# A change to a kernel

A Trainium2 kernel in raw Bass. Each change is traced through the code before it is run; then its result is given, and at the end why.

## The inputs

From the reference program:

~~~python
kernel_name = 'mk_gnn_ffn_d1_gnn_r8_6fe119'
~~~

The reference program's inputs, by name, type and shape:

~~~text
x: float32 [6250, 256]
src: int32 [200000]
dst: int32 [200000]
edge_attr_2: float32 [200000, 2]
L0_gnn_W_forward: float32 [64, 256]
L0_gnn_W_reverse: float32 [64, 256]
L0_gnn_attn_forward: float32 [1, 4, 64]
L0_ffn_gate_w: float32 [256, 16]
L0_ffn_gate_b: float32 [16]
L0_ffn_w1: float32 [16, 256, 512]
L0_ffn_b1: float32 [16, 512]
L0_ffn_w2: float32 [16, 512, 256]
L0_ffn_b2: float32 [16, 256]
L0_ffn_gamma: float32 [256]
L0_ffn_beta: float32 [256]
~~~

## The kernel

This version passes the check below. Parts that the changes do not touch are left out, as marked.

~~~python
from contextlib import ExitStack
import concourse.bass as bass
from concourse import mybir
F32 = mybir.dt.float32
BF16 = mybir.dt.bfloat16
F32R = mybir.dt.float32r
I32 = mybir.dt.int32
U32 = mybir.dt.uint32
ALU = mybir.AluOpType
ACT = mybir.ActivationFunctionType
AX = mybir.AxisListType
ds = bass.ds
P = 128
N = 6250
D = 256
HD = 64
HEADS = 4
NT = -(-N // P)
NP = NT * P
LAST = N - (NT - 1) * P
U = 7
NG = NT // U
TRIPLE = 3
PARTS = [0, 3] + list(range(6, NT, 6)) + [NT]
NPART = len(PARTS) - 1
assert all(p % TRIPLE == 0 for p in PARTS[:-1])
MOST = max(b - a for a, b in zip(PARTS, PARTS[1:]))
assert NG * U == NT and NG % 2 == 1
EDGES = 200000
K = 16
CHUNK = K * P
RING = 2
EARLY = 1
EARLY_SETS = 8
NCH = -(-EDGES // (CHUNK * RING)) * RING
NIT = NCH // RING
W = 16
WSH = 4
UPC = 8
KU = K // UPC
NU = NCH * UPC
UB = NU // 7
FILL = 2
HOT = 2 * FILL
# ... lines 45 to 55 stand in the diff
COLS = HD + HEADS
ROW = 2 * COLS
NCB = NCH // 2
assert NCB <= P and UB <= P and UB * 7 == NU
# ... lines 60 to 65 left out
assert LEAST >= 6 and NT == 2 * (LEAST - 4) + NT % (LEAST - 4)
NJ = (2 * N + E * (P - 1)) // P + 1
# ... lines 68 to 70 left out
assert LISTED < NG and (2 * LISTED * U * P - E * (P - 1)) // P >= FIRST
# ... lines 72 to 79 left out
def after(eng, sem, count):
    if isinstance(count, int) and count <= 0:
        return
    eng.wait_ge(sem, count)
def settle(eng, turns):
    eng.sem_inc(turns, 1)
# ... lines 86 to 105 left out
def build(nc, x, edge, src_hot, src_hot_t, dst, attr, w_fwd, w_rev, w_fwd_t, w_rev_t, attn_t, gate_w, gate_b,
          w1, b1, w2, b2, gamma, beta, out):
    table = nc.dram_tensor("node_table", (NP, ROW), F32).ap()
    keys = nc.dram_tensor("hot_keys", (HOT + NF, P), F32).ap()
    dispatched = nc.dram_tensor("dispatched", (SLOTS, XROW), F32).ap()
    expert_rows = nc.dram_tensor("expert_rows", (2 * NP, D), F32).ap()
    with ExitStack() as whole:
        def tensors(ctx):
            def sb(name, shape, dt=F32):
                return ctx.enter_context(nc.sbuf_tensor(name, shape, dt))
            def ps(name, shape, dt=F32):
                return ctx.enter_context(nc.psum_tensor(name, shape, dt))
            def sem(name):
                return ctx.enter_context(nc.semaphore(name))
            return sb, ps, sem
        sb, _, sem = tensors(whole)
# ... lines 122 to 143 left out
        hot_rows = sem("one_hot_rows_summed")
# ... lines 145 to 148 left out
        with ExitStack() as graph:
# ... lines 150 to 155 left out
            earlier = gsb("earlier", [P, P], BF16)
# ... lines 157 to 164 left out
            with ExitStack() as nodes:
                node_sb, _, _ = tensors(nodes)
                token_rows = node_sb("token_rows", [P, NT, D])
# ... lines 168 to 170 left out
def stage_edges(nc, tensors, g):
# ... lines 172 to 175 left out
    with ExitStack() as edges:
        esb, _, esem = tensors(edges)
        parts = esb("parts", [P, NT, 2, ROW], F32R)
        assert 2 * ROW >= D
        x_at = NP + W
        assert x_at + NT * D <= HEADS * (NP + W)
        x_rows = g["shared"][:, x_at:x_at + NT * D].rearrange("p (t d) -> p t d", t=NT)
        dst_rel = esb("dst_rel", [P, NCH * K])
        firsts = esb("firsts", [1, NU], I32)
# ... lines 185 to 193 stand in the diff
        s_x, hot_rows, keys = (g[n] for n in ("s_x", "hot_rows", "keys"))
        sources = 2 * NCH * K
        assert 9 * P + 2 * D + sources <= NP + W
        attr_head = g["shared"][:, 9 * P + 2 * D:9 * P + 2 * D + sources].rearrange("p (d c) -> p d c", d=2)
        zeroed = esem("first_sums_zeroed")
        x_zeroed = esem("other_sums_zeroed")
        index = esb("index", [P, RING, 3, K], I32)
        rows = esb("rows", [P, RING, K, ROW])
        chunk_at = 4 * MOST * ROW - EARLY * K * ROW
        assert EARLY_SETS * ROW <= chunk_at and chunk_at + 5 * NCH <= ((RING - EARLY) * K - FILL) * ROW
        index_ready = [esem(f"index_ready{s}") for s in range(RING)]
        gathered = [esem(f"gathered{s}") for s in range(RING)]
        prepared = esem("edges_prepared")
        def gather(pool, s, ks, done):
            for k in ks:
                pool.indirect_dma_start(out=rows[:, s, k, :], out_offset=None, in_=table,
                                        in_offset=bass.IndirectOffsetOnAxis(ap=index[:, s, 0, k:k + 1], axis=0))\
                    .then_inc(done, 16)
        with ExitStack() as ctx:
            sb, ps, sem = tensors(ctx)
            dst_i = dst_rel[:, :].bitcast(I32)
            attn_sb = sb("attn_sb", [HD, HEADS])
            w_all = sb("w_all", [P, KC, ROW])
# ... lines 217 to 224 left out
            spare = g["shared"]
            hot_key = spare[:, 0:3 * P].rearrange("p (b e) -> p b e", b=3)
            hot_late = spare[:, 3 * P:9 * P].rearrange("p (m b e) -> p m b e", m=2, b=3)
# ... lines 228 to 232 left out
            row = [lohi[0:1, 0, :], lohi[0:1, 1, :], behind[0:1, :]]
# ... lines 234 to 245 left out
            s_ident = sem("ident_ready")
# ... lines 247 to 267 left out
            s_init = sem("pool_steps")
            s_hot = sem("one_hot_sources_moved")
            part_of = [max(i for i in range(NPART) if PARTS[i] <= t) for t in range(NT)]
            pairs = -(-NT // 2)
            triples = -(-NT // TRIPLE)
            def pair(q):
                return range(2 * q, min(2 * q + 2, NT))
            def triple(j):
                return range(TRIPLE * j, min(TRIPLE * j + TRIPLE, NT))
            def by_act(j):
                return j % 3 == 2
            def copied(n):
                return (s_tabc[0], n // 3), (s_tabc[1], n - n // 3)
# ... lines 281 to 288 stand in the diff
                a, b = PARTS[i], PARTS[i + 1]
                return dram[a * P:b * P, :].rearrange("(u p) d -> p u d", p=P)
            @block.sync
            def _(sp):
                def load(i):
                    sp.dma_start(x_rows[:, PARTS[i]:PARTS[i + 1], :], rows_of(x, i)).then_inc(s_x[i % 4], 16)
                for d, (nat, tr) in enumerate(((g["w_fwd"], g["w_fwd_t"]), (g["w_rev"], g["w_rev_t"]))):
                    sp.dma_start(w_nat[:, d, :], nat).then_inc(s_w, 16)
                    sp.dma_start(w_all[:, :, d * COLS:d * COLS + HD],
                                 tr.rearrange("(c p) f -> p c f", p=P)).then_inc(s_w, 16)
                sp.dma_start(attn_sb[:, :], g["attn_t"]).then_inc(s_w, 16)
                for i in range(NPART):
                    after(sp, s_x[i % 4], 16 * (i // 4))
                    load(i)
# ... lines 303 to 309 stand in the diff
                sp.dma_start(attr_head, attr).then_inc(s_edge, 16)
                for i in range(NPART):
                    for copies, n in copied_part(i):
# ... lines 313 to 319 stand in the diff
            def _(pool):
                pool.memset(ident[:, :], 0.0).then_inc(s_init, 1)
                pool.wait_ge(s_init, 1)
                pool.affine_select(out=ident[:, :], in_=ident[:, :], compare_op=ALU.not_equal, fill=1.0,
                                   base=0, pattern=[[-1, P]], channel_multiplier=1).then_inc(s_ident, 1)
# ... lines 325 to 330 stand in the diff
                pool.wait_ge(s_hot, 32)
                def clear_x(i):
                    for copies, n in copied_part(i):
# ... lines 334 to 355 stand in the diff
                                       part_of_parts(i, 0).bitcast(F32), ALU.subtract).then_inc(s_init, 1)
                    clear_x(i)
                for i in range(LATE, NPART):
                    clear_x(i)
                for v in range(4):
                    pool.wait_ge(s_stored[v], 16 * ((NPART + 3 - v) // 4))
                pool.wait_ge(s_max, 2 * NPART)
                pool.wait_ge(s_init, parts_done)
                pool.wait_ge(s_low, low_late)
                for s in range(RING):
                    pool.wait_ge(index_ready[s], 16)
                    gather(pool, s, range(KG, K), early_rows)
                for s in range(EARLY + 1):
                    gather(pool, s, range(KG if s < EARLY else EARLY_SETS), gathered[s])
            @block.scalar
            def _(act):
                def copy(q):
                    n = len(pair(q))
                    act.wait_ge(s_xt, q + 1)
                    if q >= 3:
                        act.wait_ge(s_tab, (2 * q - 5) // TRIPLE + 1)
                    act.activation(x_tr[:, q % 3, 0:n, :, :].rearrange("p w c n -> p (w c n)"),
                                   p_xt[:, q % 3, 0:n * D], ACT.Copy).then_inc(s_xtc, 1)
                def table_copy(j):
                    i = part_of[TRIPLE * j]
                    act.wait_ge(s_tab, j + 1)
                    act.wait_ge(s_rstd, i + 1)
                    if i >= 4:
                        act.wait_ge(s_stored[i % 4], 16 * (i // 4))
                        act.wait_ge(s_max, 2 * (i - 3))
                        act.wait_ge(s_init, low_at[i - 4])
                    for t in triple(j):
                        u = t - PARTS[i]
                        m = t % TRIPLE
                        last = act.activation(tab[:, i % 4, u, :], p_tab[:, j % 3, m * ROW:(m + 1) * ROW], ACT.Copy,
                                              scale=rstd[:, i % 4, u:u + 1])
# ... lines 392 to 400 left out
                def high(i):
                    for copies, n in copied_part(i):
                        act.wait_ge(copies, n)
                    act.activation(part_of_parts(i, 0), tab[:, i % 4, 0:PARTS[i + 1] - PARTS[i], :],
                                   ACT.Copy).then_inc(s_part, 1)
# ... lines 406 to 432 left out
                act.wait_ge(s_hot, 48)
# ... lines 434 to 436 left out
            def _(pe):
                pe.wait_ge(s_ident, 1)
# ... lines 439 to 469 left out
                pe.wait_ge(s_ident, 3)
# ... lines 471 to 511 left out
            def _(dve):
# ... lines 513 to 549 left out
                def table_copy(j):
# ... lines 551 to 554 left out
                    if i >= 4:
                        dve.wait_ge(s_stored[i % 4], 16 * (i // 4))
                        dve.wait_ge(s_max, 2 * (i - 3))
                        dve.wait_ge(s_init, low_at[i - 4])
# ... lines 559 to 577 left out
                for i in range(NPART):
                    mine = [j for j in range(PARTS[i] // TRIPLE, -(-PARTS[i + 1] // TRIPLE)) if not by_act(j)]
                    coming = PARTS[i + 3] - PARTS[i + 2] if i + 2 < NPART else 0
# ... lines 581 to 595 left out
                dve.wait_ge(s_max, 2 * NPART)
                dve.tensor_copy(ten[:, 0:8], tab_max[:, :, :].rearrange("p d h -> p (d h)")).then_inc(s_ten, 1)
                for i in range(LATE, NPART):
                    dve.wait_ge(s_part, i + 1)
                    dve.tensor_tensor(part_of_parts(i, 1), tab[:, i % 4, 0:PARTS[i + 1] - PARTS[i], :],
                                      part_of_parts(i, 0).bitcast(F32), ALU.subtract).then_inc(s_low, 1)
# ... lines 602 to 604 left out
                dve.tensor_reduce(lohi[:, 0, :], by_unit, AX.X, ALU.min).then_inc(s_lohi, 1)
                dve.tensor_reduce(lohi[:, 1, :], by_unit, AX.X, ALU.max).then_inc(s_lohi, 1)
# ... lines 607 to 611 left out
                for m, (of, op) in enumerate(((p_xt, ALU.min), (p_tab, ALU.max))):
                    dve.tensor_reduce(lohi_c[0:UB, m, :], of[0:UB, :, :].rearrange("p a (b q) -> p (a b) q", q=P)
                                      [:, 0:7, :], AX.X, op).then_inc(s_lohi, 1)
                dve.wait_ge(s_mp, 2)
                dve.tensor_reduce(ten_max[:, :], p_d[0:10, 0:P], AX.X, ALU.max).then_inc(s_tenc, 1)
                dve.wait_ge(s_mp, 3)
                for m, of in enumerate((p_xt, p_tab)):
                    dve.tensor_copy(row[m][:, 0:4 * UB], of[0:1, 0, 0:4 * UB])
                    dve.tensor_copy(row[m][:, 4 * UB:NU], of[0:1, 1, 0:3 * UB]).then_inc(s_lohi, 1)
                dve.wait_ge(s_lohi, 6)
                by_chunk = [row[m].rearrange("p (c u) -> p c u", u=UPC) for m in range(3)]
                base, most, widest, count, until = (chunk[:, m, :] for m in range(5))
# ... lines 624 to 628 left out
                dve.sem_inc(s_lohi, 1)
# ... lines 630 to 646 left out
                for h, (lo_b, behind_b) in enumerate(((p_a, p_c), (p_b, p_tab[:, 1, :]))):
                    half = slice(h * (NU // 2), (h + 1) * (NU // 2))
                    dve.tensor_tensor(by_unit[:, half, :], by_unit[:, half, :],
                                      lo_b[:, 0:NU // 2].unsqueeze(2).broadcast_to([P, NU // 2, KU]),
                                      ALU.subtract)
# ... lines 652 to 657 left out
                link(dve.tensor_reduce(small[:, 8:9], small[:, 4:8], AX.X, ALU.max))
# ... lines 659 to 661 left out
                dve.wait_ge(s_init, 2)
                dve.tensor_copy(neg_shift[:, :], p_d[:, 2 * P:2 * P + 1]).then_inc(prepared, 1)
        with ExitStack() as ctx:
            sb, ps, sem = tensors(ctx)
            msg = sb("msg", [P, K, MSG])
            hot = sb("hot", [P, K, W], BF16)
            hot_ex = sb("hot_ex", [P, K, HEADS, W])
            raw = sb("raw", [P, K, HEADS])
            score = sb("score", [P, K, HEADS])
            rel_x = sb("rel_x", [P, K])
# ... lines 672 to 687 stand in the diff
            fwd_part = sem("forward_part_ready")
            rev_score = sem("reverse_scores_ready")
            raw_ready = sem("raw_scores_ready")
            msg_ready = sem("messages_ready")
# ... lines 692 to 695 left out
            val_ready = sem("weighted_hot_ready")
            summed = sem("window_summed")
            added = sem("window_added")
            x_hot = sem("extra_hot_ready")
# ... lines 700 to 707 stand in the diff
                for s in range(begun, RING):
                    step(s, s, 0, loaded)
                with eng.Fori(1, NIT - 2) as it:
                    loaded = begin(it)
                    for s in range(RING):
                        step(it * RING + s, s, it, loaded)
                for it in range(NIT - 2, NIT):
                    loaded = begin(it)
                    for s in range(RING):
                        step(it * RING + s, s, it, loaded)
            def final(c):
                return isinstance(c, int) and c == NCH - 1
            def arrived(c, it):
                return 16 * (KG * it + (K_LAST if final(c) else K if whole(it) else KG))
            def whole(it):
                return isinstance(it, int) and it == NIT - 1
            def all_rows(eng, c, s, it):
                eng.wait_ge(gathered[s], arrived(c, it))
                if isinstance(it, int) and it == 0:
                    eng.wait_ge(early_rows, 16 * HOT)
                elif not whole(it):
                    eng.wait_ge(hot_kept, 2 * (fill_of(s, it) + FILL))
            def fill_of(s, it):
                return (it - 1) * HOT + s * FILL
            def coming(s, it, ahead, j):
                t, jt = (s + ahead) % RING, it + (s + ahead) // RING
                if isinstance(jt, int) and not 0 < jt < NIT - 1:
                    return None
                return fill_of(t, jt) + j, t, jt, j
# ... lines 737 to 743 left out
            def sum_units(pe, psum, weighted, units):
                per = K // units
                for k in range(K):
                    u = k // per
                    last = pe.matmul(psum[0:MSG, u * HEADS * W:(u + 1) * HEADS * W], msg[:, k, :],
                                     weighted[:, k, :, :].rearrange("p h w -> p (h w)"),
                                     start=(k % per == 0), stop=(k % per == per - 1))
                return last
            @block.sync
# ... lines 753 to 759 stand in the diff
                    sp.wait_ge(attr_ready, c - RING + 1)
                    sp.dma_start(index[:, s, :, :], edge[c] if isinstance(c, int)
                                 else edge[ds(c, 1)].rearrange("a p m k -> (a p) m k")).then_inc(index_ready[s], 16)
                sp.wait_ge(early_rows, 16 * HOT)
                chunks(sp, lambda it: None, step, RING)
            @block.gpsimd
            def _(pool):
                def step(c, s, it, _):
                    pool.wait_ge(index_ready[s], 16 * (it + 1))
                    after(pool, msg_ready, c - RING + 1)
                    settle(pool, turns)
                    begun = EARLY_SETS if isinstance(c, int) and c == EARLY else 0
                    sets = K_LAST if final(c) else K if whole(it) else KG
# ... lines 773 to 781 left out
                    pool.wait_ge(msg_ready, c)
# ... lines 783 to 785 left out
                chunks(pool, lambda it: None, step, EARLY)
            @block.scalar
            def _(act):
                def step(c, s, it, _):
# ... lines 790 to 810 stand in the diff
                def begin(it):
                    return load_own(pe, extras[:, ds(it * RING, RING)], EXTRA * (MAXWIN + 2))
                def step(c, s, it, loaded):
                    if coming(s, it, 1, 1):
                        fetch(*coming(s, it, 1, 1))
                    pe.wait_ge(msg_ready, c + 1)
                    pe.wait_ge(val_ready, c + 1)
                    after(pe, added, UPC * c)
                    sum_units(pe, p_win[:, :], hot_ex[:, :, :, :], UPC).then_inc(summed, 1)
                    extra_sums(c, loaded[s])
                    if coming(s, it, 2, 0):
                        fetch(*coming(s, it, 2, 0))
                def extra_sums(c, word):
                    with pe.If(word > EXTRA - 1):
                        ahead, = load(pe, before[:, ds(c, 1)], NCH * (MAXWIN + 1))
                        with pe.Fori(0, word >> 13) as j:
                            pe.wait_ge(x_hot, ahead + j + 1)
                            sum_units(pe, p_x, hot_ex[:, :, :, :], 1).then_inc(x_summed, 1)
# ... lines 829 to 844 stand in the diff
                chunks(pe, begin, step)
            @block.vector
            def _(dve):
                def begin(it):
                    return load_own(dve, extras[:, ds(it * RING, RING)], EXTRA * (MAXWIN + 2))
                def first_of(word):
                    return nc.s_assert_within(word & (EXTRA - 1), 0, NP - 1)
                def add_window(psum, node):
                    to = acc[:, :, ds(node, W)]
                    return dve.tensor_tensor(to, to, psum.rearrange("p (h w) -> p h w", h=HEADS), ALU.add)
                def step(c, s, it, loaded):
                    all_rows(dve, c, s, it)
                    dve.wait_ge(attr_ready, c + 1)
                    dve.tensor_tensor(rows[:, s, :, 0:COLS], rows[:, s, :, 0:COLS],
                                      attr_p[:, 0, :].unsqueeze(2).broadcast_to([P, K, COLS]), ALU.mult)\
                       .then_inc(fwd_part, 1)
                    dve.tensor_tensor(p_part[:, :, :], rows[:, s, :, COLS:COLS + HD],
                                      attr_p[:, 1, :].unsqueeze(2).broadcast_to([P, K, HD]), ALU.mult)\
                       .then_inc(rev_part, 1)
# ... lines 864 to 871 stand in the diff
                    dve.tensor_tensor(hot[:, :, :],
                                      dst_rel[:, ds(c * K, K)].unsqueeze(2).broadcast_to([P, K, W]),
                                      iota_p.unsqueeze(1).broadcast_to([P, K, W]), ALU.is_equal)\
                       .then_inc(hot_ready, 1)
                    dve.wait_ge(fwd_part, c + 1)
                    dve.wait_ge(rev_score, c + 1)
                    dve.tensor_tensor(raw[:, :, :], rows[:, s, :, HD:COLS], rev_p, ALU.add).then_inc(raw_ready, 1)
# ... lines 879 to 886 stand in the diff
                    dve.tensor_tensor(run_max[:, 0:real, :], run_max[:, 0:real, :], score[:, 0:real, :], ALU.max)\
                       .then_inc(max_taken, 1)
                    dve.wait_ge(rev_part, c + 1)
                    after(dve, summed, c)
                    dve.tensor_tensor(msg[:, :, 0:HD], rows[:, s, :, 0:HD], p_part[:, :, :], ALU.add)\
                       .then_inc(msg_ready, 1)
                    dve.wait_ge(hot_ready, c + 1)
                    dve.wait_ge(exp_ready, c + 1)
                    dve.tensor_tensor(
                        hot_ex[:, :, :, :],
                        hot[:, :, :].unsqueeze(2).broadcast_to([P, K, HEADS, W]),
# ... lines 898 to 931 stand in the diff
                    for u in range(UPC):
                        after(dve, added, c * UPC + u)
                        add_window(p_win[0:MSG, u * HEADS * W:(u + 1) * HEADS * W], words[u])\
                            .then_inc(added, 1)
                def extra_windows(c, s, word):
                    with dve.If(word > EXTRA - 1):
                        ahead, = load(dve, before[:, ds(c, 1)], NCH * (MAXWIN + 1))
                        dve.wait_ge(summed, c + 1)
                        here = dst_rel[:, ds(c * K, K)]
                        dve.tensor_scalar(rel_x[:, :], here, float(W), FAR, ALU.is_lt, ALU.mult)
# ... lines 942 to 945 left out
                        dve.tensor_tensor(rel_x[:, :].rearrange("p (u k) -> p u k", u=UPC),
                                          rel_x[:, :].rearrange("p (u k) -> p u k", u=UPC),
                                          behind[:, ds(c * UPC, UPC)].unsqueeze(2).broadcast_to([P, UPC, KU]),
                                          ALU.add)
                        dve.drain()
                        with dve.Fori(0, word >> 13) as j:
                            dve.tensor_tensor(hot[:, :, :],
                                              rel_x[:, :].unsqueeze(2).broadcast_to([P, K, W]),
                                              iota_x[:, :].unsqueeze(1).broadcast_to([P, K, W]), ALU.is_equal)
                            dve.drain()
                            dve.tensor_tensor(
                                hot_ex[:, :, :, :],
                                hot[:, :, :].unsqueeze(2).broadcast_to([P, K, HEADS, W]),
                                ex_p.unsqueeze(3).broadcast_to([P, K, HEADS, W]), ALU.mult)\
                               .then_inc(x_hot, 1)
                            dve.tensor_scalar(iota_x[:, :], iota_x[:, :], float(W), None, ALU.add)
                            dve.wait_ge(x_summed, ahead + j + 1)
                            node = nc.s_assert_within(first_of(word) + j * W, 0, NP - 1)
                            add_window(p_x[0:MSG, :], node)
# ... lines 965 to 976 stand in the diff
def stage_nodes(nc, tensors, g):
    block = g["block"]
    token_rows, expert_f, expert_of_tile, row_of_tile, more_turns, run_end, pad_row, dispatched = (
        g[n] for n in ("token_rows", "expert_f", "expert_of_tile", "row_of_tile", "more_turns", "run_end",
# ... lines 981 to 983 left out
    gate_w_sb, gate_b_sb, earlier, ones_b, iota_e, pad_expert, pad_far = (
        g[n] for n in ("gate_w_sb", "gate_b_sb", "earlier", "ones_b", "iota_e", "pad_expert", "pad_far"))
    G = 2 * U
    GB = 4
    GROUPS = [(0, GB), (GB, U)]
    with ExitStack() as ctx:
        brief, ps, sem = tensors(ctx)
# ... lines 991 to 1015 left out
        place = sb("place", [P, E, G])
        slot_f = sb("slot_f", [P, G])
        slot_i = sb("slot_i", [P, 2, G], I32)
        spare = sb("spare", [P, E * NT + (2 + E) * NJ])
# ... lines 1020 to 1082 left out
        def _(sp):
            sp.dma_start(gate_w_sb[:, :, :], g["gate_w"].rearrange("(c p) e -> p c e", p=P)).then_inc(s_in, 16)
            sp.dma_start(gate_b_sb[:, :], g["gate_b"].partition_broadcast(P)).then_inc(s_in, 16)
            sp.wait_ge(g["hot_rows"], NF - HOT)
# ... lines 1087 to 1095 left out
            sp.wait_ge(s_st, NT)
# ... lines 1097 to 1101 left out
        def _(pool):
            pool.memset(earlier[:, :], 1.0).then_inc(s_c2, 1)
            pool.memset(pad_expert[:, :], float(E)).then_inc(s_c2, 1)
# ... lines 1105 to 1109 left out
            pool.iota(iota_e[:, :], pattern=[[1, E]], base=0, channel_multiplier=0,
                      allow_small_or_imprecise_dtypes=True).then_inc(s_c, 1)
            pool.wait_ge(s_c2, 3)
            pool.affine_select(out=earlier[:, :], in_=earlier[:, :], compare_op=ALU.is_gt, fill=0.0,
                               base=0, pattern=[[1, P]], channel_multiplier=-1).then_inc(s_c, 1)
            for pad in (pad_expert, pad_far):
                pool.affine_select(out=pad[:, :], in_=pad[:, :], compare_op=ALU.is_ge, fill=0.0,
                                   base=-LAST, pattern=[[0, 1]], channel_multiplier=1).then_inc(s_c, 1)
            pool.wait_ge(s_hm, 1)
            pool.memset(restart[:, :, :], 1.0).then_inc(s_c2, 1)
            for tile, n, by, rows in ((iota_m, NT, P, 0), (iota_j, NJ, 1, 0), (region, E, CAP, 0), (token, U, P, 1)):
                pool.iota(tile[:, :], pattern=[[by, n]], base=0, channel_multiplier=rows,
                          allow_small_or_imprecise_dtypes=True).then_inc(s_c, 1)
            pool.iota(total[:, :, 0], pattern=[[CAP, E]], base=0, channel_multiplier=0,
                      allow_small_or_imprecise_dtypes=True).then_inc(s_c, 1)
# ... lines 1125 to 1137 left out
        def _(act):
            act.wait_ge(s_top, 1)
            act.activation(eps4[:, :], top4[:, :], ACT.Exp, bias=neg_shift[0:HEADS, 0:1]).then_inc(s_eps, 1)
            def stage(i, a, b):
                for u in range(a, b):
                    t = i * U + u
                    after(act, s_gt, t - reuse(u, GB, U) + 1)
                    act.activation(staged[:, u % GB, :, :], acc[:, :, ds(t * P, P)], ACT.Copy).then_inc(s_st, 1)
            def totals(i):
                act.wait_ge(s_pre, i + 1)
                after(act, s_slot, STEPS * i)
                act.activation(total[:, :, 1:1 + G], p_n[:, 1, 0:E * G].rearrange("p (e g) -> p e g", g=G),
                               ACT.Copy).then_inc(s_tot, 1)
# ... lines 1151 to 1158 left out
            def normalised(i, v, k):
                act.wait_ge(s_rc, 2 * i + 2)
                after(act, sent[v], 16 * G * k)
                for u in range(U):
                    act.activation(xn[:, v, u, 0:D], tile_row(token_rows, i * U + u), ACT.Identity,
                                   bias=nmr[:, u:u + 1], scale=rstd[:, u:u + 1]).then_inc(s_nm, 1)
# ... lines 1165 to 1248 left out
        def _(dve):
# ... lines 1250 to 1256 left out
            dve.tensor_reduce(top4[:, :], p_s[0:HEADS, 0:P], AX.X, ALU.max).then_inc(s_top, 1)
# ... lines 1258 to 1443 left out
def stage_experts(nc, tensors, g):
# ... lines 1445 to 1451 left out
    with ExitStack() as ctx:
        sb, ps, sem = tensors(ctx)
# ... lines 1454 to 1467 left out
        p_x = ps("p_x4", [P, 2, 512])
# ... lines 1469 to 1505 left out
        def load(eng, of, i, first, n, most=E - 1):
# ... lines 1507 to 1509 left out
        def _(pool):
# ... lines 1511 to 1543 left out
            pool.wait_ge(s_xb, NT)
            pool.sem_inc(returned, 1)
        @block.sync
        def _(sp):
# ... lines 1548 to 1553 left out
            def fetch_rows(j, r, row):
# ... lines 1555 to 1557 left out
                sp.dma_start(xs[:, r, :], dispatched[ds(row, P), :]).then_inc(s_xs[r], 16)
# ... lines 1559 to 1563 left out
                    state["row"] = load(sp, row_of_tile, i, AHEAD, 1 if last else R5, E * CAP)
# ... lines 1565 to 1572 left out
            def padding():
                sp.wait_ge(g["run_known"], 1)
                sp.wait_ge(g["constants"], CONSTANTS)
                for e in range(0, E, 4):
                    ends = nc.values_load_multi_w_load_instructions(
                        run_end[:, e:e + 4], engines=[sp.engine], min_val=0, max_val=SLOTS - P)[1]
                    for end in ends:
                        sp.dma_start(dispatched[ds(end, P), :], pad_row[:, :]).then_inc(padded, 16)
# ... lines 1581 to 1673 left out
        def _(dve):
# ... lines 1675 to 1711 left out
            def step(j, r, i, last):
                if behind(r, last, 1):
                    e, = load(dve, expert_of_tile, i, r, 1)
                else:
                    e, coming = load(dve, expert_of_tile, i, r, 2)
# ... lines 1717 to 1722 left out
    with ExitStack() as ctx:
        sb, ps, sem = tensors(ctx)
        gamma = sb("gamma", [P, D])
        LOADED, STORED, KEPT, SUMS = 3, 2, 4, 4
# ... lines 1727 to 1793 left out
        def _(act):
# ... lines 1795 to 1810 left out
            for n in range(count):
# ... lines 1812 to 1814 left out
                for t in tiles[n]:
                    u = t - spots[n]
                    after(act, s_gm, t - KEPT + 1)
                    act.activation(p_norm[:, t % KEPT, 0:D], y0[:, n % LOADED, u, :], ACT.Identity,
                                   bias=nmr[:, n % 2, u:u + 1], scale=rstd[:, n % 2, u:u + 1]).then_inc(s_nm, 1)
# ... lines 1820 to 1822 left out
        def _(pool):
# ... lines 1824 to 1829 left out
            for n in range(count):
                if n + 1 < count:
                    add_rows(n + 1)
                for t in tiles[n]:
                    row = out_rows[:, n % STORED, t - spots[n], :]
                    pool.wait_ge(s_gm, t + 1)
                    pool.tensor_tensor(row, row, tile_row(token_rows, t), ALU.add).then_inc(s_f, 1)
# ... lines 1837 to 1892 left out
def tile_row(rows, t, at=0, n=D):
# ... lines 1894 to 1939 left out
~~~

## The check

Each version is built for the chip and then run in the instruction-level simulator with its race detector on. The run must end, and the outputs must be finite and agree with the reference within bounds. A version can fail by a data race, a semaphore race, a deadlock, NaN or inf, wrong values, a read of memory that it has not written, or a refusal by the build. The simulator fills memory that was never written with NaN and refuses most reads of bytes that still belong to an earlier tile. The race detector takes semaphore waits and drains, with what follows from them, as order. Queue order serves between TensorE's matmuls and transposes, except in the row-tile case below; on another engine it does not order a compute instruction's write after an earlier compute instruction's read, whatever the distance. It also counts as data races, when nothing orders them, two engines on one PSUM bank and 32-partition quadrant, reads included; two matmuls from different row tiles of one tiling mode into one bank and quadrant; and two Pool instructions in which different Q7 cores both read or both write the same 16 partitions, the cores being counted from each operand's start partition. A wait on an engine's compute instruction covers its earlier compute instructions. Most reads of SBUF or PSUM bytes last written under another tensor's name are refused, padding included.

## Change 1, to the kernel above

~~~diff
--- before.py
+++ after.py
@@ -45,11 +45,13 @@
 NF = HOT * (NIT - 1)
 KG = K - FILL
 K_LAST = -(-(EDGES - (NCH - 1) * CHUNK) // P)
-GP = -(-NT // 3)
-HALF = -(-GP // 2)
-ORDER = list(range(HALF)) + list(range(NT - 2 * GP, GP)) + list(range(HALF, NT - 2 * GP))
+PLACES = 7
+GP = NT // PLACES
+assert GP * PLACES == NT
+assert 4 < PLACES <= 8
+KEYED = 18
 EXTRA = 8192
-assert HOT == FILL * RING and FILL == 2 and EARLY < RING and NF % 3 == 0 and HALF <= NT - 2 * GP and UPC * HEADS * W <= 512
+assert HOT == FILL * RING and FILL == 2 and EARLY < RING and NF % 3 == 0 and UPC * HEADS * W <= 512
 assert K_LAST > EARLY_SETS
 MAXWIN = NP // W
 MSG = HD + 1
@@ -185,9 +187,10 @@
         extras = esb("extras", [1, NCH], I32)
         before = esb("before", [1, NCH], I32)
         behind = esb("behind", [P, NU])
-        third = esb("third", [P, 3, NF])
+        place = esb("place_of_source", [P, NF])
+        place_no = esb("place_no", [P, PLACES])
         key = esb("key", [P, RING, FILL, P])
-        onehot = esb("onehot", [P, GP, P], F32R)
+        onehot = esb("onehot", [P, FILL, GP, P], F32R)
         group_first = esb("group_first", [P, GP])
         key_ready = [esem(f"keys_loaded{s}") for s in range(RING)]
         early_rows = esem("early_rows_gathered")
@@ -281,8 +284,8 @@
             def copied_part(i):
                 return copied(-(-PARTS[i + 1] // TRIPLE))
             LATE = NPART - 3
-            low_at = {i: 13 + i for i in range(LATE)}
-            parts_done, low_late = 12 + LATE, NPART - LATE
+            low_at = {i: KEYED + 1 + i for i in range(LATE)}
+            parts_done, low_late = KEYED + LATE, NPART - LATE
             def part_of_parts(i, m):
                 return parts[:, PARTS[i]:PARTS[i + 1], m, :]
             def rows_of(dram, i):
@@ -303,7 +306,7 @@
                     if i == 1:
                         sp.dma_start(hot_key[0:NF // 3, :, :].bitcast(I32),
                                      g["src_hot"].rearrange("(a b) p -> a b p", b=3)).then_inc(s_hot, 16)
-                        sp.dma_start(third[:, 0, :].bitcast(I32), g["src_hot_t"]).then_inc(s_hot, 16)
+                        sp.dma_start(place[:, :].bitcast(I32), g["src_hot_t"]).then_inc(s_hot, 16)
                 sp.dma_start(dst_i[:, :], dst).then_inc(s_edge, 16)
                 for s in range(RING):
                     sp.dma_start(index[:, s, :, :], edge[s]).then_inc(index_ready[s], 16)
@@ -313,7 +316,7 @@
                         sp.wait_ge(copies, n)
                     sp.dma_start(rows_of(table, i), tab[:, i % 4, 0:PARTS[i + 1] - PARTS[i], :])\
                       .then_inc(s_stored[i % 4], 16)
-                sp.wait_ge(s_init, 12)
+                sp.wait_ge(s_init, KEYED)
                 sp.dma_start(keys[HOT:HOT + NF, :].rearrange("(a b) p -> a b p", b=3), hot_key[0:NF // 3, :, :]).then_inc(s_hot, 16)
                 sp.wait_ge(s_hot, 48)
             @block.gpsimd
@@ -325,6 +328,8 @@
                 pool.memset(ones[:, :], 1.0).then_inc(s_ident, 1)
                 pool.iota(iota_w[:, :], pattern=[[1, W]], base=0, channel_multiplier=0,
                           allow_small_or_imprecise_dtypes=True).then_inc(s_ident, 1)
+                pool.iota(place_no[:, :], pattern=[[GP * P, PLACES]], base=0, channel_multiplier=0,
+                          allow_small_or_imprecise_dtypes=True).then_inc(s_ident, 1)
                 pool.iota(group_first[:, :], pattern=[[P, GP]], base=0, channel_multiplier=1,
                           allow_small_or_imprecise_dtypes=True).then_inc(s_ident, 1)
                 pool.memset(g["shared"][0:MSG, x_at + NT * D:HEADS * (NP + W)], 0.0).then_inc(s_init, 1)
@@ -334,22 +339,25 @@
                         pool.wait_ge(copies, n)
                     pool.memset(x_rows[0:MSG, PARTS[i]:PARTS[i + 1], :], 0.0).then_inc(x_zeroed, 1)
                 source = hot_key[0:NF // 3, :, :]
-                late = [hot_late[0:NF // 3, m, :, :] for m in range(2)]
+                late = hot_late[0:NF // 3, 0, :, :]
+                rest, step = (spare[:, 6 * P + m * NF:6 * P + (m + 1) * NF] for m in range(2))
                 pool.tensor_copy(source, source.bitcast(I32)).then_inc(s_init, 1)
-                pool.tensor_copy(third[:, 0, :], third[:, 0, :].bitcast(I32)).then_inc(s_init, 1)
-                pool.wait_ge(s_init, 4)
-                for m in range(2):
-                    pool.tensor_scalar(late[m], source, float((m + 1) * GP * P), float(GP * P), ALU.is_ge, ALU.mult)\
-                        .then_inc(s_init, 1)
-                for m in range(2):
-                    pool.tensor_scalar(third[:, m + 1, :], third[:, 0, :], float((m + 1) * GP * P), None, ALU.is_ge)\
-                        .then_inc(s_init, 1)
-                pool.wait_ge(s_init, 8)
-                pool.tensor_tensor(source, source, late[0], ALU.subtract).then_inc(s_init, 1)
-                pool.tensor_scalar(third[:, 0, :], third[:, 1, :], -1.0, 1.0, ALU.mult, ALU.add).then_inc(s_init, 1)
-                pool.wait_ge(s_init, 10)
-                pool.tensor_tensor(source, source, late[1], ALU.subtract).then_inc(s_init, 1)
-                pool.tensor_tensor(third[:, 1, :], third[:, 1, :], third[:, 2, :], ALU.subtract).then_inc(s_init, 1)
+                pool.tensor_copy(rest, place[:, :].bitcast(I32)).then_inc(s_init, 1)
+                n = 4
+                pool.wait_ge(s_init, n)
+                pool.tensor_copy(place[:, :], rest).then_inc(s_init, 1)
+                for much in (4, 2, 1):
+                    for of, by in ((source, late), (rest, step)):
+                        pool.tensor_scalar(by, of, float(much * GP * P), float(much * GP * P), ALU.is_ge, ALU.mult)\
+                            .then_inc(s_init, 1)
+                    n += 2 + (much == 4)
+                    pool.wait_ge(s_init, n)
+                    for of, by in ((source, late), (rest, step)):
+                        pool.tensor_tensor(of, of, by, ALU.subtract).then_inc(s_init, 1)
+                    n += 2
+                    pool.wait_ge(s_init, n)
+                pool.tensor_tensor(place[:, :], place[:, :], rest, ALU.subtract).then_inc(s_init, 1)
+                assert n + 1 == KEYED
                 for i in range(LATE):
                     pool.wait_ge(s_part, i + 1)
                     pool.tensor_tensor(part_of_parts(i, 1), tab[:, i % 4, 0:PARTS[i + 1] - PARTS[i], :],
@@ -672,16 +680,19 @@
             iota_x = sb("iota_x", [P, W])
             p_part = ps("p_part", [P, K, HD])
             p_win = ps("p_win", [P, 512])
-            p_hot = ps("p_hot", [P, FILL, 512])
-            p_x = p_hot[:, 0, TRIPLE * ROW:TRIPLE * ROW + HEADS * W]
+            p_hot = ps("p_hot", [P, FILL, 2, 512])
             p_dve = ps("p_dve", [P, 512])
-            p_attr = ps("p_attr", [P, 512])
-            p_ex = ps("p_ex", [P, 512])
-            iota_p = p_dve[:, 0:W]
-            rev_p = p_dve[:, W:W + K * HEADS].rearrange("p (k h) -> p k h", k=K)
-            group_p = p_dve[:, W + K * HEADS:W + K * HEADS + GP]
-            attr_p = p_attr[:, 0:2 * K].rearrange("p (d k) -> p d k", d=2)
-            ex_p = p_ex[:, 0:K * HEADS].rearrange("p (k h) -> p k h", k=K)
+            small_at = [0]
+            def in_small(n):
+                small_at[0] += n
+                assert small_at[0] <= 512
+                return p_dve[:, small_at[0] - n:small_at[0]]
+            iota_p = in_small(W)
+            rev_p = in_small(K * HEADS).rearrange("p (k h) -> p k h", k=K)
+            group_p = in_small(GP)
+            attr_p = in_small(2 * K).rearrange("p (d k) -> p d k", d=2)
+            ex_p = in_small(K * HEADS).rearrange("p (k h) -> p k h", k=K)
+            p_x = in_small(HEADS * W)
             turns = sem("pool_turns")
             attr_ready = sem("edge_weights_ready")
             rev_part = sem("reverse_part_ready")
@@ -700,8 +711,6 @@
             x_summed = sem("extra_window_summed")
             s_iota = sem("iota_in_psum")
             hot_built = sem("one_hot_ready")
-            hot_half = sem("one_hot_first_half_used")
-            hot_third = sem("one_hot_rows_first_third")
             hot_kept = sem("one_hot_rows_kept")
             def chunks(eng, begin, step, begun=0):
                 loaded = begin(0)
@@ -753,7 +762,7 @@
             def _(sp):
                 def step(c, s, it, _):
                     if not whole(it):
-                        sp.wait_ge(hot_built, 2 * FILL * (c - 1))
+                        sp.wait_ge(hot_built, FILL * (c - 1))
                         sp.dma_start(key[:, s, :, :], keys[ds(c * FILL, FILL), :].partition_broadcast(P))\
                           .then_inc(key_ready[s], 16)
                     after(sp, gathered[s], 16 * KG * it)
@@ -790,21 +799,12 @@
                     after(act, msg_ready, c)
                     act.wait_ge(index_ready[s], 16 * (it + 1))
                     act.activation(attr_p, index[:, s, 1:3, :].bitcast(F32), ACT.Copy).then_inc(attr_ready, 1)
-                    if coming(s, it, 1, 0):
-                        keep_first(c + 1, *coming(s, it, 1, 0))
                     act.wait_ge(score_ready, c + 1)
                     after(act, val_ready, c)
                     act.activation(ex_p, score[:, :, :], ACT.Exp, bias=neg_shift[:, 0:1])\
                        .then_inc(exp_ready, 1)
-                    if coming(s, it, 1, 1):
-                        keep_first(c + 1, *coming(s, it, 1, 1))
-                def keep_first(c, f, s, it, j):
-                    act.wait_ge(hot_rows, f + 1)
-                    after(act, msg_ready, c - RING + 1)
-                    act.activation(rows[:, s, KG + j, :], p_hot[:, j, 0:ROW], ACT.Copy, scale=third[:, 0, ds(f, 1)])\
-                       .then_inc(hot_third, 1)
                 act.wait_ge(prepared, 1)
-                act.wait_ge(s_init, 12)
+                act.wait_ge(s_init, KEYED)
                 chunks(act, lambda it: None, step)
             @block.tensor
             def _(pe):
@@ -829,16 +829,13 @@
                         pe.nop()
                 def fetch(f, s, it, j):
                     after(pe, hot_kept, 2 * (f - FILL + 1))
-                    for gr in ORDER:
-                        if gr in (0, ORDER[HALF]):
-                            pe.wait_ge(hot_built, 2 * (HOT + f) + 1 + (gr > 0))
-                        width = len(range(gr, NT, GP))
+                    pe.wait_ge(hot_built, HOT + f + 1)
+                    for gr in range(GP):
                         for m in range(2):
-                            last = pe.matmul(p_hot[:, j, 0:width * ROW], onehot[:, gr, :],
-                                             parts[:, gr:NT:GP, m, :], start=(gr == 0 and m == 0),
-                                             stop=(gr == ORDER[-1] and m == 1))
-                        if gr == HALF - 1:
-                            last.then_inc(hot_half, 1)
+                            for d in range(2):
+                                last = pe.matmul(p_hot[:, j, d, 0:PLACES * COLS], onehot[:, j, gr, :],
+                                                 parts[:, gr:NT:GP, m, d * COLS:(d + 1) * COLS],
+                                                 start=(gr == 0 and m == 0), stop=(gr == GP - 1 and m == 1))
                     last.then_inc(hot_rows, 1)
                 pe.wait_ge(s_init, parts_done)
                 pe.wait_ge(s_low, low_late)
@@ -864,8 +861,6 @@
                     dve.tensor_tensor(rev_p, rows[:, s, :, COLS + HD:ROW],
                                       attr_p[:, 1, :].unsqueeze(2).broadcast_to([P, K, HEADS]), ALU.mult)\
                        .then_inc(rev_score, 1)
-                    if coming(s, it, 1, 1):
-                        second_half(*coming(s, it, 1, 1))
                     if isinstance(c, int) and c == 0:
                         dve.wait_ge(s_iota, 1)
                     after(dve, val_ready, c)
@@ -879,8 +874,6 @@
                     dve.wait_ge(raw_ready, c + 1)
                     dve.scalar_tensor_tensor(out=score[:, :, :], in0=raw[:, :, :], scalar=0.2, in1=raw[:, :, :],
                                              op0=ALU.mult, op1=ALU.max).then_inc(score_ready, 1)
-                    if coming(s, it, 1, 0):
-                        keep_others(*coming(s, it, 1, 0))
                     dve.wait_ge(score_ready, c + 1)
                     after(dve, max_taken, c)
                     real = K_LAST if final(c) else K
@@ -898,34 +891,33 @@
                         ex_p.unsqueeze(3).broadcast_to([P, K, HEADS, W]), ALU.mult)\
                        .then_inc(val_ready, 1)
                     extra_windows(c, s, loaded[s])
+                    if coming(s, it, 1, 0):
+                        keep(*coming(s, it, 1, 0))
                     if coming(s, it, 1, 1):
-                        keep_others(*coming(s, it, 1, 1))
+                        keep(*coming(s, it, 1, 1))
                     if coming(s, it, 2, 0):
-                        first_half(*coming(s, it, 2, 0))
-                        second_half(*coming(s, it, 2, 0))
+                        build_hot(*coming(s, it, 2, 0))
                     finish(c)
                     if coming(s, it, 2, 1):
-                        first_half(*coming(s, it, 2, 1))
-                def first_half(f, s, it, j):
+                        build_hot(*coming(s, it, 2, 1))
+                def build_hot(f, s, it, j):
                     dve.wait_ge(key_ready[s], 16 * it)
-                    after(dve, hot_half, f)
-                    build_hot(s, j, 0, HALF)
-                def second_half(f, s, it, j):
-                    after(dve, hot_rows, f)
-                    build_hot(s, j, HALF, GP)
-                def build_hot(s, j, a, b):
-                    dve.tensor_tensor(onehot[:, a:b, :],
-                                      key[:, s, j, :].unsqueeze(1).broadcast_to([P, b - a, P]),
-                                      group_p[:, a:b].unsqueeze(2).broadcast_to([P, b - a, P]), ALU.is_equal)\
+                    after(dve, hot_rows, f - FILL + 1)
+                    dve.tensor_tensor(onehot[:, j, :, :],
+                                      key[:, s, j, :].unsqueeze(1).broadcast_to([P, GP, P]),
+                                      group_p.unsqueeze(2).broadcast_to([P, GP, P]), ALU.is_equal)\
                        .then_inc(hot_built, 1)
-                def keep_others(f, s, it, j):
-                    dve.wait_ge(hot_third, f + 1)
-                    row = rows[:, s, KG + j, :]
-                    for m in range(1, 3):
-                        after(dve, hot_kept, 2 * f + m - 1)
-                        dve.scalar_tensor_tensor(out=row, in0=p_hot[:, j, m * ROW:(m + 1) * ROW],
-                                                 scalar=third[:, m, ds(f, 1)], in1=row, op0=ALU.mult, op1=ALU.add)\
-                           .then_inc(hot_kept, 1)
+                def keep(f, s, it, j):
+                    dve.wait_ge(hot_rows, f + 1)
+                    found = p_hot[:, j, :, 0:PLACES * COLS].rearrange("p d (v c) -> p d v c", v=PLACES)
+                    for d in range(2):
+                        last = dve.scalar_tensor_tensor(
+                            out=found[:, d], in0=place_no[:, :].unsqueeze(2).broadcast_to([P, PLACES, COLS]),
+                            scalar=place[:, ds(f, 1)], in1=found[:, d], op0=ALU.is_equal, op1=ALU.mult)
+                    last.then_inc(hot_kept, 1)
+                    dve.wait_ge(hot_kept, 2 * f + 1)
+                    dve.tensor_reduce(rows[:, s, KG + j, :].rearrange("p (d c) -> p d c", d=2),
+                                      found.rearrange("p d v c -> p d c v"), AX.X, ALU.add).then_inc(hot_kept, 1)
                 def finish(c):
                     words = load_own(dve, firsts[:, ds(c * UPC, UPC)], NP - 1)
                     dve.wait_ge(summed, c + 1)
@@ -965,12 +957,12 @@
                             dve.drain()
                         dve.nop()
                 dve.memset(msg[:, :, HD:MSG], 1.0)
-                dve.sem_inc(hot_built, 2 * HOT)
+                dve.sem_inc(hot_built, HOT)
                 dve.tensor_copy(iota_p, iota_w[:, :]).then_inc(s_iota, 1)
-                dve.wait_ge(s_ident, 4)
+                dve.wait_ge(s_ident, 5)
                 dve.tensor_copy(group_p, group_first[:, :]).then_inc(s_iota, 1)
                 dve.wait_ge(s_iota, 2)
-                dve.wait_ge(s_init, 12)
+                dve.wait_ge(s_init, KEYED)
                 dve.wait_ge(zeroed, 1)
                 dve.wait_ge(x_zeroed, NPART)
                 chunks(dve, begin, step)
~~~

### Trace

1. Hunks in order.
   - Constants: GP 17 → 7, PLACES = 7, KEYED = 18, ORDER and HALF removed.
   - `third` becomes `place` and `place_no`; onehot becomes [P,2,7,P].
   - low_at and parts_done follow KEYED.
   - The src_hot_t load goes to `place`; sp's keys wait uses KEYED.
   - Pool: one new iota on s_ident and a digit-peeling sequence on s_init.
   - PSUM: p_hot grows to [P,2,2,512]; p_attr and p_ex go, and attr_p, ex_p and p_x move into p_dve.
   - hot_half and hot_third are removed; sp waits on FILL * (c - 1).
   - ACT loses keep_first. PE fetch is rewritten.
   - DVE loses the half builds and gets build_hot(f) and keep, placed after extra_windows.
   - DVE start-up waits change.

2. Constants. NT = 49 and GP = 7, so the assert holds. NCH = 98, NIT = 49, NF = 4*48 = 192. Onehot falls from 17*128*4 = 8704 B to 7168 B, and `third` at 2304 B becomes 768 + 28 B. SBUF shrinks.

3. PSUM banks. p_part is 16*64 = 1024 fp32, two banks. p_win takes one, p_hot 2*2 = 4, p_dve one. The total is 8, which fits. in_small adds up to 16+64+7+32+64+64 = 247, within 512.

4. Pool counts on s_init. The ident memset gives 1, the shared memset 2, the two copies 4. The copy back to place gives 5, the first scalars 7, subtracts 9, then 11, 13, 15, 17, and the last subtract 18. The waits n = 4, 7, 9, 11, 13, 15, 17 match, and n + 1 == 18 holds. Is every overwrite ordered? place is overwritten after wait 4, which covers its reader; `late` and `step` are rewritten after waits 9 and 13, which cover the subtracts reading them. Closed.

5. Scratch. `late` is columns 3P to 6P; rest and step are 768..960 and 960..1152, and 9P = 1152, while attr_head begins at 1664. They fit exactly and do not overlap attr_head. Each is written before it is read.

6. Arithmetic. Peeling 3584, 1792 and 896 leaves the source mod 896, and place = original - rest = 896*v with v 0..6. place_no is 896*v. Node = 128*gr + p + 896*v is tile gr + 7v, exactly parts[:, gr:NT:GP]. Values are right.

7. s_ident: affine 1, ones 2, iota_w 3, place_no 4, group_first 5. DVE waits for 5, which also covers place_no for keep. PE's wait for 3 still comes after ident and ones.

8. Matmuls in fetch. The output is 7*68 = 476 columns, within one bank; d = 0 and d = 1 are in separate banks, so each start at gr 0, m 0 clears only its own bits. Both operands are F32R. Legal.

9. keep's operands. The scalar_tensor_tensor takes in0 from SBUF and in1 from PSUM, one PSUM tensor input, and writes fp32 in PSUM. The reduce reads [P,2,68,7] and writes [P,2,68]; it waits for `hot_kept` 2f + 1, which covers both products. Nothing illegal appears.

10. Handshakes at a middle chunk c. PE fetches f = 2c-1 in step c, needing hot_built 4+2c, met by the build at the end of DVE step c-1, and hot_kept 2(f-1) = 4c-4, met by keeps through f = 2c-3 in step c-1. DVE then keeps 2c-2 and 2c-1, and builds 2c (wait hot_rows 2c-1) and 2c+1 (wait hot_rows 2c). All are supplied by PE before its later waits. At chunk 2, sp needs hot_built 2, and the initial sem_inc gives 4; key of chunk c reuses the slot of c-2, whose builds bring the count to 4 + 2(c-3) = 2(c-1). No cycle.

11. Does keep's row write overtake the readers of the old rows? PE fetches those fills only after `pe.wait_ge(msg_ready, c + 1)` of its step, so the hot_rows wait carries the earlier msg reads. Ordered for both j.

12. Now the shared bank. p_dve holds iota_p, rev_p and group_p, used by DVE, plus attr_p and ex_p, written by ACT, and p_x, written by PE. Every operand spans 128 partitions, or the first 65 in the case of p_x, so each pair of engines meets in quadrant 0. The Trainium skill's PSUM page says two engines on one bank and quadrant collide whatever the columns, reads included. Each ACT write must therefore be ordered with every DVE access to the bank.

13. ex_p write at chunk c: it follows score_ready c+1. DVE's rev_p, hot (iota_p) and raw (rev_p) come before score, and score waits on raw_ready, so they are covered. DVE after score does run_max in SBUF and msg with p_part; hot_ex waits for exp_ready c+1. Ordered.

14. attr_p write at chunk c: the waits are `after(act, msg_ready, c)` and `act.wait_ge(index_ready[s], 16 * (it + 1))`. Take c = 1. msg_ready reaches 1 on the msg instruction of chunk 0. After it, DVE waits hot_ready and exp_ready 1 and issues hot_ex, whose second operand is `ex_p.unsqueeze(3)`, a read of p_dve. ACT has already incremented exp_ready 1, and index_ready[1] reached 16 in the preparation stage, where Pool waited for it. So ACT may write attr_p(1) while DVE reads ex_p(0). Is there a wait on val_ready before attr_p? `after(act, val_ready, c)` stands only after the attr_p activation, before ex_p. DVE's hot_ex does not wait for attr_ready 2 either. Nothing orders the pair.

15. Later, the same ACT write is unordered with build_hot's read of group_p, which follows msg on DVE in every middle chunk. When extra windows run, DVE reads and PE writes p_x in this bank, against the same ACT write. The old p_attr bank had kept attr_p apart from these accesses; that separation is gone.

16. Weighing: the setup, arithmetic, counts and operand rules close. The unordered pair at chunk 0/1, attr_p write against hot_ex's ex_p read in the p_dve bank, exists on every run and both become ready on the same msg increment. The forecast is a PSUM bank conflict reported by the race detector, ahead of any value comparison.

Verdict before the run: it fails with a data race (chance of passing: 4 in 100).

### Result

The version failed with a data race.

~~~text
PsumBankConflict: PSUM bank conflict (core 0): Activation WRITE(p_dve) and the earlier DVE WRITE(p_dve) both use PSUM bank 7, partitions 0-31, and nothing orders them: the earlier instruction is DVE instruction #194 and engine Activation is only synchronized with DVE instructions through #191.
Prior Instruction I-2544 : DVE TensorCopy wait:S[ident_ready]>=5 out=[dt.float32@p_dve_set+80:[[512, 128], [1, 7]]] in=[dt.float32@group_first_set:[[7, 128], [1, 7]]]  update:S[iota_in_psum]++1
Current Instruction I-1649 : ACT Activation wait:S[index_ready0]>=16 out=[dt.float32@p_dve_set+87:[[512, 128], [1, 32]]] in=[dt.float32@index_set+16:[[96, 128], [1, 32]], 0, 1, 0] func=ActivationFunctionType.Copy  update:S[edge_weights_ready]++1
~~~

## Trying a fix

Steps 12, 14 and 15 found it. The message shows an earlier pair: I-1649 writes `attr_p` (column 87) and #194, I-2544, writes `group_p` (column 80); ACT knows DVE only through #191, likely `prepared`. All eight banks are taken, so ACT's outputs `attr_p` and `ex_p` need SBUF.

~~~diff
--- before.py
+++ after.py
@@ -188,4 +188,6 @@
         before = esb("before", [1, NCH], I32)
         behind = esb("behind", [P, NU])
+        attr_now = esb("attr_now", [P, 2, K])
+        ex_now = esb("ex_now", [P, K, HEADS])
         place = esb("place_of_source", [P, NF])
         place_no = esb("place_no", [P, PLACES])
@@ -691,6 +693,6 @@
             rev_p = in_small(K * HEADS).rearrange("p (k h) -> p k h", k=K)
             group_p = in_small(GP)
-            attr_p = in_small(2 * K).rearrange("p (d k) -> p d k", d=2)
-            ex_p = in_small(K * HEADS).rearrange("p (k h) -> p k h", k=K)
+            attr_p = attr_now[:, :, :]
+            ex_p = ex_now[:, :, :]
             p_x = in_small(HEADS * W)
             turns = sem("pool_turns")
~~~

ACT no longer touches `p_dve`. PE's `p_x` writes follow `x_hot`, and DVE's next access to that bank follows `x_summed`. The existing `msg_ready`, `attr_ready`, `score_ready`, `val_ready` and `exp_ready` waits still order the moved data. The 384 bytes fit in the 3044 that the change freed. Risks remain in left-out lines: bytes reused by the node stage, or a bank conflict around the larger `p_hot` that this stop hid. Chance of passing: 80 in 100.

The patched version passed the check.

The pass confirms that taking ACT out of `p_dve` closes the conflict; the patched version was not run on a chip. It cures the fault and adds no waits. "need SBUF" is too strong: added waits could order the accesses too. The 3044 freed bytes leave out `group_first`, which shrinks from 68 to 28 bytes; by shape the change freed 3084. The patch gives up PSUM for `attr_p` and `ex_p`, so `hot_ex` reads two SBUF tensors. PE's `p_x` stays in the bank, ordered by `x_hot` and `x_summed`.

## Why change 1 failed

The deciding rule, from the Trainium skill's PSUM page and the check, is that two engines on one bank and quadrant need an order, even at disjoint columns. Before the change `p_attr` and `p_ex` were separate banks. DVE's start-up copies signal only `s_iota`, for which ACT never waits. On a chip an overlap raises `PSUM_COLLISION` and can drop writes or corrupt reads; whether these two overlap in time is untested.

The trace in hindsight. Steps 12 and 14 decided it: the shared bank and ACT's missing waits.

Step 16 forecast the right kind of failure, ahead of any value comparison, but at the pair of "chunk 0/1": the reported pair has the start-up `group_p` copy, which step 7 passed by. Its "both become ready on the same msg increment" is false: `hot_ex` waits for `hot_ready` and `exp_ready`, and only follows msg in DVE's queue.

Step 11 says "only after `pe.wait_ge(msg_ready, c + 1)` of its step". For j = 1 the fetch stands before that wait; the previous step's wait, `msg_ready` at c, covers the readers.

The later pairs of steps 14 and 15 were not reached. The patched version has none of those with ACT, which no longer touches `p_dve`.

To carry over. When small PSUM tensors of different engines are merged into one bank and share a 32-partition quadrant, check every access of one engine against every access of the other for an order that follows from the waits, beginning with the start-up writes before the loop, even where the columns are disjoint.
